# A change to a kernel

A Trainium2 kernel in raw Bass. Each change is traced through the code before it is run; then its result is given, and at the end why.

## The inputs

From the reference program:

~~~python
kernel_name = 'mk_macaron_d2_jaxref_r4_281ae0'
~~~

The reference program's inputs, by name, type and shape:

~~~text
L0_attn_x: float32 [16, 512, 256]
L0_attn_Wqkv: float32 [3, 768, 256]
L0_attn_bqkv: float32 [3, 768]
L0_attn_Wout: float32 [3, 256, 256]
L0_attn_bout: float32 [3, 256]
L0_ffn_W_up: float32 [1024, 256]
L0_ffn_W_down: float32 [256, 1024]
L0_ffn_W_q: float32 [512, 256]
L0_ffn_keys: float32 [4, 64, 2, 64]
L0_ffn_down_embed: float32 [1024, 256]
L0_ffn_up_embed: float32 [1024, 256]
L1_attn_Wq: float32 [256, 256]
L1_attn_Wk: float32 [256, 256]
L1_attn_Wv: float32 [256, 256]
L1_ffn_W_r: float32 [256, 256]
L1_ffn_W_k: float32 [256, 256]
L1_ffn_W_v: float32 [256, 256]
L1_ffn_mu_r: float32 [256]
L1_ffn_mu_k: float32 [256]
~~~

## The kernel

This version passes the check below. Parts that the changes do not touch are left out, as marked.

~~~python
import itertools
from contextlib import ExitStack
import numpy as np
import concourse.bass as bass
from concourse import mybir
from concourse.alu_op_type import AluOpType as ALU
ACT = mybir.ActivationFunctionType
AX = mybir.AxisListType
F32 = mybir.dt.float32
F32R = mybir.dt.float32r
P = 128
B, S, D = 16, 512, 256
N = B * S
DC = D // P
# ... lines 15 to 17 left out
        self.group, self.step, self.unroll = group + step // unroll if step // unroll else group, step % unroll, unroll
# ... lines 19 to 22 left out
    def exists(self, first=0, last=None):
        if not isinstance(self.group, int):
            return True
        n = self.group * self.unroll + self.step
        return n >= first and (last is None or n < last)
# ... lines 28 to 33 left out
        self.sem, self.marks, self.inc = sem, marks, inc
    def mark(self, instruction, name=None):
        assert name is None or name in self.marks
        instruction.then_inc(self.sem, self.inc)
    def wait(self, engine, turn, name=None, alone=False):
        at = self.marks.index(name) + 1 if name else len(self.marks)
        n = len(self.marks) * self.inc
        engine.wait_ge(self.sem, turn.times(n, at * self.inc))
        if alone:
            engine.nop(nofuse=True)
# ... lines 44 to 57 left out
    def sbuf(self, name, *shape, dt=F32):
        return self.ctx.enter_context(self.nc.sbuf_tensor(f"{self.name}_{name}", [P, *shape], dt))
    def psum(self, name, *shape):
        return self.ctx.enter_context(self.nc.psum_tensor(f"{self.name}_{name}", [P, *shape], F32))
    def sem(self, name):
        return self.ctx.enter_context(self.nc.semaphore(f"{self.name}_{name}"))
    def track(self, name, *marks, inc=1):
        return Track(self.sem(name), *(marks or (name,)), inc=inc)
def matmul_split(pe, out, lhs, rhs, start, stop):
    (lh, ll), (rh, rl) = lhs, rhs
    pe.matmul(out, lh, rl, start=start, stop=False)
    pe.matmul(out, ll, rh, start=False, stop=False)
    return pe.matmul(out, lh, rh, start=False, stop=stop)
class Norm:
    def __init__(self, m, tiles, x_of, half):
        self.tiles, self.x_of, self.half = tiles, x_of, half
        self.bs, self.mv = m.sbuf("bs", 2, tiles, 6), m.sbuf("mv", 2, tiles, 2)
        self.ve, self.rstd = m.sbuf("ve", 2, tiles), m.sbuf("rstd", 2, tiles)
        self.d_ln = m.track("d_ln", "bn", "mv")
        self.g_ln = m.track("g_ln", "ve", "rstd")
        self.d_h = m.track("d_h")
    def statistics(self, dve, t):
        k, x = t.step % 2, self.x_of(t)
        for v in range(self.tiles):
            last = dve.bn_stats(self.bs[:, k, v, :], x[:, v, :])
        self.d_ln.mark(last, "bn")
        self.d_ln.wait(dve, t, "bn", alone=True)
        for v in range(self.tiles):
            last = dve.bn_aggr(self.mv[:, k, v, :], self.bs[:, k, v, :])
        self.d_ln.mark(last, "mv")
    def root(self, pool, t):
        k = t.step % 2
        self.d_ln.wait(pool, t, "mv", alone=True)
        self.g_ln.mark(pool.tensor_scalar(self.ve[:, k, :], self.mv[:, k, :, 1], EPS, None, ALU.add), "ve")
        self.g_ln.wait(pool, t, "ve")
        self.g_ln.mark(pool.tensor_tensor(self.rstd[:, k, :], self.ve[:, k, :],
                                          self.half[:, 0:1].to_broadcast([P, self.tiles]), ALU.pow), "rstd")
    def scale(self, dve, t, h):
        k, x = t.step % 2, self.x_of(t)
        self.g_ln.wait(dve, t, "rstd")
        for v in range(self.tiles):
            last = dve.tensor_scalar(h[:, v, :], x[:, v, :], self.mv[:, k, v, 0:1],
                                     self.rstd[:, k, v:v + 1], ALU.subtract, ALU.mult)
        self.d_h.mark(last)
def slot_wait(e, tracks, t):
    k = len(tracks)
    e.wait_ge(tracks[t.step % k].sem, t.group * (16 * (t.unroll // k)) + 16 * (t.step // k + 1))
def row_tiles(a, t):
    return a[t.rows(S), :].rearrange("(v p) d -> p v d", p=P)
HEADS, KEYS, TOP = 4, 64, 8
# ... lines 108 to 110 left out
V = 2
EC = EXPERTS // P
HALF = EC // 2
def expert_ffn(nc, name, src, dst, w):
    with ExitStack() as ctx:
        m = Memory(nc, ctx, name)
        ws = [m.sbuf(f"ws{k}", DC, 2 * HEADS * KEYS, dt=F32R) for k in "hl"]
# ... lines 118 to 121 left out
        ident, half = m.sbuf("ident", P), m.sbuf("half", 1)
        xt = [m.sbuf(f"xt{k}", V, D) for k in range(4)]
        yt = [m.sbuf(f"yt{k}", V, D) for k in range(2)]
        h = m.sbuf("h", V, D)
        hT = [[m.sbuf(f"hT{r}{k}", DC, V * P, dt=F32R) for k in "hl"] for r in range(4)]
# ... lines 127 to 139 left out
        raw = [q[0][:, n, :] for n in range(2 * DC)]
# ... lines 141 to 147 left out
        s_id, s_q, s_e, s_z, s_fold, s_ws, s_hi, s_lo = (
            m.sem(k) for k in ("s_id", "s_q", "s_e", "s_z", "s_fold", "s_ws", "s_hi", "s_lo"))
        s_ld = [m.track(f"s_ld{k}", inc=16) for k in range(4)]
        s_st = [m.track(f"s_st{k}", inc=16) for k in range(2)]
        norm = Norm(m, V, lambda t: xt[t.step % 4], half)
        shift, a_h = m.sbuf("shift", 2, 2, V), m.track("a_h")
        g_shift = m.track("g_shift", "product", "shift")
        t_hT, a_hT, d_hT = m.track("t_hT"), m.track("a_hT"), m.track("d_hT")
        t_sim = m.track("t_sim", "0", "1")
        a_sim = m.track("a_sim", "0", "1")
        parts = [f"{v}{hd}" for v in range(V) for hd in range(HEADS)]
# ... lines 159 to 174 left out
        d_out = m.track("d_out", "0", "1")
        count, unroll = N // (V * P), 16
        rows = lambda a, t: a[t.rows(V * P), :].rearrange("(v p) d -> p v d", p=P)
        first, end = Turn(0, 0, unroll), Turn(count // unroll - 1, unroll - 1, unroll)
        with nc.Block() as block:
            @block.sync
            def _(sp):
                def load(t):
                    k = t.step % 4
                    sp.dma_start(xt[k][:], rows(src, t)).then_inc(s_ld[k].sem, 16)
                def store(t):
                    k = t.step % 2
                    d_out.wait(sp, t, "1")
                    sp.dma_start(rows(dst, t), yt[k][:]).then_inc(s_st[k].sem, 16)
# ... lines 189 to 195 left out
                for n, (k, t, c) in enumerate(split):
                    sp.dma_start(raw[n], w[k][c * P:(c + 1) * P, :]).then_inc(s_raw[n], 16)
# ... lines 198 to 202 left out
                def step(t):
                    if (t - 1).exists():
                        store(t - 1)
                    if (t + 3).exists(last=count):
                        load(t + 3)
                turns(sp, count, unroll, step)
                store(end)
                for k in range(2):
                    sp.wait_ge(s_st[k].sem, 16 * (count // 2))
            @block.gpsimd
            def _(pool):
# ... lines 214 to 230 left out
                def summed(t, v, k):
                    a_silu.wait(pool, t, f"back{v}" if k else f"front{v}")
# ... lines 233 to 238 left out
                def clamps(t, v):
                    d_mask.wait(pool, t, f"{v}tail")
                    g_tail.wait(pool, t, f"scale{v}")
                    g_tail.mark(pool.tensor_tensor(u8[:, v], u8[:, v], tail[:, v], ALU.mult), f"use{v}")
                def root(t):
                    k = t.step % 2
                    norm.root(pool, t)
                    norm.g_ln.wait(pool, t, "rstd")
                    g_shift.mark(pool.tensor_tensor(shift[:, k, 0, :], norm.mv[:, k, :, 0], norm.rstd[:, k, :], ALU.mult), "product")
                    g_shift.wait(pool, t, "product", alone=True)
                    g_shift.mark(pool.tensor_scalar(shift[:, k, 1, :], shift[:, k, 0, :], -1.0, None, ALU.mult), "shift")
                pool.wait_ge(s_z, 2)
# ... lines 251 to 283 left out
            def _(pe):
                def turn_h(t):
                    a_h.wait(pe, t)
# ... lines 287 to 293 left out
                def similar(t, v):
                    if v == 0:
                        a_hT.wait(pe, t)
# ... lines 297 to 339 left out
                def dense(t, v):
                    if v:
                        d_out.wait(pe, t, "0")
                    else:
                        a_hid.wait(pe, t, "3")
                        if (t - 1).exists():
                            d_out.wait(pe, t - 1, "1")
# ... lines 347 to 360 left out
                pe.wait_ge(s_id, 16)
# ... lines 362 to 365 left out
                pe.wait_ge(s_lo, DC)
# ... lines 367 to 369 left out
                pe.wait_ge(s_lo, 2 * DC)
# ... lines 371 to 406 left out
            def _(act):
                def normed(t):
                    k = t.step % 2
                    g_shift.wait(act, t)
                    slot_wait(act, s_ld, t)
                    if (t - 1).exists():
                        t_hT.wait(act, t - 1)
                    for v in range(V):
                        last = act.activation(h[:, v, :], xt[t.step % 4][:, v, :], ACT.Identity,
                                              bias=shift[:, k, 1, v:v + 1], scale=norm.rstd[:, k, v:v + 1])
                    a_h.mark(last)
                def turn_h(t):
                    t_hT.wait(act, t)
                    a_hT.mark(act.copy(hT[t.step % 4][0][:].rearrange("p c n -> p (c n)"), p_sim[:]))
# ... lines 421 to 433 left out
                def exps(t, v, heads):
                    d_top.wait(act, t, f"negm{v}")
                    for hd in heads:
                        g_grid.wait(act, t, f"{v}{hd}")
                        a_exp.mark(act.activation(grid[v][:, hd, :], grid[v][:, hd, :], ACT.Exp,
                                                  bias=negm[:, v, hd:hd + 1]), f"{v}{hd}")
                def turned(t, v, k):
                    t_wT.wait(act, t, f"{v}{k}")
                    if (t - 1).exists():
                        t_out.wait(act, t - 1, str(v))
                    a_wT.mark(act.copy(wT[v][:, k * HALF:(k + 1) * HALF, :], p_wT[:]), f"{v}{k}")
# ... lines 445 to 471 left out
                def upper(n):
                    k, t, c = split[n]
                    act.wait_ge(s_raw[n], 16)
                    act.copy(t[0][:, c, :], raw[n]).then_inc(s_hi, 1)
# ... lines 476 to 478 left out
                act.copy(ws[0][:].rearrange("p c n -> p (c n)"), p_dot[:]).then_inc(s_ws, 1)
# ... lines 480 to 514 left out
            def _(dve):
                def front(t):
                    slot_wait(dve, s_ld, t)
                    norm.statistics(dve, t)
                def turned(t):
                    a_hT.wait(dve, t)
                    x = hT[t.step % 4]
                    d_hT.mark(dve.tensor_tensor(x[1][:].rearrange("p c n -> p (c n)"), p_sim[:],
                                                x[0][:].rearrange("p c n -> p (c n)").bitcast(F32),
                                                ALU.subtract))
                def maxes(t, v, picks):
                    if picks[0] == 0:
                        a_sim.wait(dve, t, str(v), alone=True)
# ... lines 528 to 537 left out
                def best(t, v):
                    g_cand.wait(dve, t, str(v), alone=True)
                    if (t - 1).exists():
                        a_te.wait(dve, t - 1, str(v), alone=True)
# ... lines 542 to 549 left out
                def inverse(t, v):
                    a_te.wait(dve, t, str(v))
                    d_rz.mark(dve.tensor_reduce(z[:, v, :], te[:, v, :, 0:TOP], AX.X, ALU.add), f"z{v}")
                    d_rz.wait(dve, t, f"z{v}")
                    d_rz.mark(dve.reciprocal(rz[:, v, :], z[:, v, :]), f"rz{v}")
                def mask(t, v, hd):
# ... lines 556 to 564 left out
                    d_mask.mark(dve.scalar_tensor_tensor(out=p_u[:], in0=grid[v][:, hd, :],
                                                         scalar=te[:, v, hd, TOP - 1:TOP], in1=p_dot[:],
                                                         op0=ALU.is_ge, op1=ALU.mult), f"{v}{hd}")
                def weigh(t, v, hd):
# ... lines 569 to 571 left out
                    d_mul.mark(dve.scalar_tensor_tensor(out=q[v][:, hd, :], in0=p_u[:],
                                                        scalar=rz[:, v, hd:hd + 1], in1=grid[v][:, hd, :],
                                                        op0=ALU.mult, op1=ALU.mult), f"{v}{hd}")
                def tail_dots(t, v):
                    for hd in range(HEADS):
                        last = dve.scalar_tensor_tensor(
                            out=u8[:, v, hd, :], in0=te[:, v, hd, TOP:], scalar=te[:, v, hd, TOP - 1:TOP],
                            in1=p_dot[:, EXPERTS - 1:EXPERTS].to_broadcast([P, TOP]), op0=ALU.is_ge, op1=ALU.mult)
                    d_mask.mark(last, f"{v}tail")
                def output(t, v):
                    t_out.wait(dve, t, str(v))
                    if v == 0 and (t - 2).exists():
                        slot_wait(dve, s_st, t - 2)
                    d_out.mark(dve.scalar_tensor_tensor(
                        out=yt[t.step % 2][:, v, :], in0=p_y[:, v, :], scalar=0.5,
                        in1=xt[t.step % 4][:, v, :], op0=ALU.mult, op1=ALU.add), str(v))
                def lower(n):
                    k, t, c = split[n]
                    dve.wait_ge(s_hi, n + 1)
                    dve.tensor_tensor(t[1][:, c, :], raw[n], t[0][:, c, :].bitcast(F32), ALU.subtract).then_inc(s_lo, 1)
                dve.memset(kt, 0.0).then_inc(s_z, 1)
                dve.memset(half[:], -0.5).then_inc(s_z, 1)
                front(first)
                turned(first)
                dve.wait_ge(s_ws, 1)
                dve.tensor_tensor(ws[1][:].rearrange("p c n -> p (c n)"), p_dot[:],
                                  ws[0][:].rearrange("p c n -> p (c n)").bitcast(F32), ALU.subtract).then_inc(s_ws, 1)
                lower(0)
                lower(1)
                front(first + 1)
                maxes(first, 0, range(3 * HEADS))
                best(first, 0)
                lower(2)
                lower(3)
                maxes(first, 1, range(3 * HEADS))
                best(first, 1)
                front(first + 2)
                turned(first + 1)
                inverse(first, 0)
                def step(t):
                    before, after, later = (t - 1).exists(), (t + 1).exists(last=count), (t + 2).exists(last=count)
                    for v in range(V):
                        mask(t, v, 0)
                        if before:
                            output(t - 1, v)
                        weigh(t, v, 0)
                        if after:
                            maxes(t + 1, v, range(0, 3))
                        mask(t, v, 1)
                        if after:
                            maxes(t + 1, v, range(3, 5))
                        weigh(t, v, 1)
                        if after:
                            maxes(t + 1, v, range(5, 8))
                        mask(t, v, 2)
                        if after:
                            maxes(t + 1, v, range(8, 10))
                        weigh(t, v, 2)
                        if after:
                            maxes(t + 1, v, range(10, 12))
                        mask(t, v, 3)
                        tail_dots(t, v)
                        weigh(t, v, 3)
                        if after:
                            best(t + 1, v)
                        if v == 0:
                            inverse(t, 1)
                    if later:
                        turned(t + 2)
                    if (t + 3).exists(last=count):
                        front(t + 3)
                    if after:
                        inverse(t + 1, 0)
                turns(dve, count, unroll, step)
                output(end, 0)
                output(end, 1)
def channel_mix(nc, name, src, dst, w):
# ... lines 649 to 826 stand in the diff
SEGS = S // P
BRANCH_WEIGHT = float(np.float32(1) / np.float32(3))
def dilated_attention(nc, name, src, dst, w):
    with ExitStack() as ctx:
        m = Memory(nc, ctx, name)
        UR = BR * SEGS
        QUAD = 4
        ROWS = 8
        AHEAD = SEGS + 1
        EARLY = SEGS - 1
        wq, wk, wv = ([[m.sbuf(f"w{n}{br}{k}", DC, D, dt=F32R) for k in "hl"] for br in range(BR)] for n in "qkv")
        wo = m.sbuf("wo", BR, DC, D)
        bq, bk, bv = (m.sbuf(k, BR, DC) for k in ("bq", "bk", "bv"))
        par, qs = m.sbuf("par", 2), m.sbuf("qs", 2)
        bqs = m.sbuf("bqs", 2, BR, DC)
        spread = m.sbuf("spread", DC, P)
        bvr = m.sbuf("bvr", BR, DC, P)
        bo, bos = m.sbuf("bo", BR, D), m.sbuf("bos", 3, D)
        ident, half = m.sbuf("ident", P), m.sbuf("half", 1)
        xt = [m.sbuf(f"xt{k}", SEGS, D) for k in range(2)]
        xb = [m.sbuf(f"xb{k}", SEGS, D) for k in range(2)]
        yt = [m.sbuf(f"yt{k}", SEGS, D) for k in range(2)]
        h = m.sbuf("h", SEGS, D)
        hT = [[m.sbuf(f"hT{r}{k}", DC, S, dt=F32R) for k in "hl"] for r in range(2)]
        qz = [m.sbuf(f"qz{br}", DC, 2, S) for br in range(BR)]
        kT = [m.sbuf(f"kT{br}", DC, S) for br in range(BR)]
        va = [m.sbuf(f"va{br}", SEGS, MH // 2, 4, HD) for br in range(BR)]
        mneg = m.sbuf("mneg", QUAD, QUAD)
        z = [m.sbuf(f"z{k}", QUAD, QUAD) for k in range(2)]
        rz = m.sbuf("rz", SLOT)
        rzT = m.sbuf("rzT", P)
        ex = [m.sbuf(f"ex{k}", QUAD, QUAD, P) for k in range(2)]
        exT = [m.sbuf(f"exT{k}", QUAD, QUAD, P) for k in range(2)]
        rep = m.sbuf("rep", DC, P)
        raw = [ex[n // 2][:].rearrange("p i n q -> p (i n q)")[:, n % 2 * BR * DC * D:(n % 2 + 1) * BR * DC * D]
               .rearrange("p (r c d) -> p r c d", r=BR, c=DC) for n in range(3)]
        split = (("aq", wq), ("ak", wk), ("av", wv))
        oT = [[m.sbuf(f"oT{r}{br}", DC, S) for br in range(BR)] for r in range(2)]
# ... lines 865 to 868 left out
        p_v, p_rep = p_vr[:, 0, :], p_vr[:, 1, :].rearrange("p (c n) -> p c n", c=DC)
        p_o = p_ox[:, 0, :].rearrange("p (c n) -> p c n", c=DC)
        p_y, p_h = p_ox[:, 1, 0:P], p_ox[:, 1, P:2 * P]
        s_w, s_id, s_c, s_b = m.sem("s_w"), m.sem("s_id"), m.sem("s_c"), m.sem("s_b")
        rows, units = B, B * UR
        s_raw = [m.sem(f"s_raw{n}") for n in range(3)]
        s_hi, s_lo, s_p = m.sem("s_hi"), m.sem("s_lo"), m.sem("s_p")
        SETUP = 4
        quads = [str(b) for b in range(QUAD)]
        s_ld = [m.track(f"s_ld{k}", inc=16) for k in range(2)]
        s_st = [m.track(f"s_st{k}", inc=16) for k in range(2)]
        norm = Norm(m, SEGS, lambda r: xt[r.step % 2], half)
        g_xb = m.track("g_xb")
        parts = [str(b) for b in range(UR)]
        t_hT, d_hi, d_hT = (m.track(k, *parts) for k in ("t_hT", "d_hi", "d_hT"))
        t_qk, a_qk, t_v, a_v = (m.track(k) for k in ("t_qk", "a_qk", "t_v", "a_v"))
# ... lines 885 to 887 left out
        t_y, d_y = m.track("t_y", *parts), m.track("d_y", *parts)
        row_of = lambda t: Turn(t.group, t.step // UR, ROWS)
        ur_of = lambda t: t.step % UR
        first_unit, first_row = Turn(0, 0, ROWS * UR), Turn(0, 0, ROWS)
        last_unit = Turn(units // (ROWS * UR) - 1, ROWS * UR - 1, ROWS * UR)
        last_row = Turn(rows // ROWS - 1, ROWS - 1, ROWS)
# ... lines 894 to 911 left out
        with nc.Block() as block:
            @block.sync
            def _(sp):
                def load(r):
                    sp.dma_start(xt[r.step % 2][:], row_tiles(src, r)).then_inc(s_ld[r.step % 2].sem, 16)
                load(first_row)
                sp.dma_start(ident[:], w["ident"]).then_inc(s_id, 16)
                for n, (k, t) in enumerate(split):
                    sp.dma_start(raw[n], w[k].rearrange("r (c p) d -> p r c d", p=P)).then_inc(s_raw[n], 16)
                for t, k in ((bq, "abq"), (bk, "abk"), (bv, "abv"), (par, "parity")):
                    sp.dma_start(t[:], w[k]).then_inc(s_p, 16)
                load(first_row + 1)
                sp.dma_start(spread[0:SLOT], w["spread"]).then_inc(s_w, 16)
                sp.dma_start(bo[:].rearrange("p r d -> p (r d)"),
                             w["abo"].rearrange("(o r) d -> o (r d)", o=1).to_broadcast([P, BR * D])).then_inc(s_w, 16)
                sp.dma_start(wo[:], w["ao"].rearrange("r (c p) d -> p r c d", p=P)).then_inc(s_w, 16)
                def store(r):
                    d_y.wait(sp, r)
                    sp.dma_start(row_tiles(dst, r), yt[r.step % 2][:]).then_inc(s_st[r.step % 2].sem, 16)
                def step(r):
                    if (r + 2).exists(last=rows):
                        norm.d_h.wait(sp, r)
                        g_xb.wait(sp, r)
                        load(r + 2)
                    if (r - 1).exists():
                        store(r - 1)
                turns(sp, rows, ROWS, step)
                store(last_row)
                for k in range(2):
                    sp.wait_ge(s_st[k].sem, 16 * (rows // 2))
            @block.gpsimd
            def _(pool):
                pool.wait_ge(s_c, 1)
                def biased(r):
                    slot_wait(pool, s_ld, r)
                    if (r - 2).exists():
                        d_y.wait(pool, r - 2)
                    for v in range(SEGS):
                        last = pool.tensor_tensor(xb[r.step % 2][:, v, :], xt[r.step % 2][:, v, :], bos[:, 2, :], ALU.add)
                    g_xb.mark(last)
                def scale(r):
                    k = r.step % 2
                    norm.g_ln.wait(pool, r, "rstd", alone=True)
                    if (r - 1).exists():
                        t_hT.wait(pool, r - 1, "7", alone=True)
# ... lines 957 to 965 left out
                def step(t):
                    u, r = ur_of(t), row_of(t)
                    if u == 2 and (r + 2).exists(last=rows):
                        norm.root(pool, r + 2)
                        scale(r + 2)
                    if u == 7 and (r + 1).exists(last=rows):
                        biased(r + 1)
                turns(pool, units, ROWS * UR, step)
            @block.tensor
            def _(pe):
                pe.wait_ge(s_id, 16)
                def turn_h(r, b):
                    norm.d_h.wait(pe, r)
                    v, c = b // DC, b % DC
                    t_hT.mark(pe.transpose(p_h, h[:, v, c * P:(c + 1) * P], ident[:]), str(b))
# ... lines 981 to 1057 left out
                norm.d_h.wait(pe, first_row)
# ... lines 1059 to 1061 left out
                pe.wait_ge(s_lo, 3 * BR)
                for j in range(SEGS):
# ... lines 1064 to 1066 left out
                    if j == 1:
                        norm.d_h.wait(pe, first_row + 1)
# ... lines 1069 to 1073 left out
                pe.wait_ge(s_w, 16 * 3)
# ... lines 1075 to 1121 left out
            def _(act):
                def project(t):
# ... lines 1124 to 1126 left out
                    if j < DC:
                        for e in range(2):
                            last = act.activation(placed(qz[br][:, c, e, :], br), natural(p_pr[:], br), ACT.Identity,
                                                  bias=bqs[:, e, br, c:c + 1], scale=qs[:, e:e + 1])
                    else:
                        last = act.activation(placed(kT[br][:, c, :], br), natural(p_pr[:], br), ACT.Identity,
                                              bias=bk[:, br, c:c + 1])
                    a_qk.mark(last)
                def value(t):
                    br, j = ur_of(t) // SEGS, t.step % SEGS
                    t_v.wait(act, t)
                    a_v.mark(act.copy(va[br][:, j, :, 0:4:3, :], p_v.rearrange("p (h two d) -> p h two d", two=2, d=HD)))
                def exps(t, quads):
                    if quads[0] == 0 and (t - 2).exists():
                        t_ex.wait(act, t - 2, "3")
                    for i in quads:
                        d_max.wait(act, t, str(i))
                        for n in range(QUAD):
                            last = act.activation(ex[t.step % 2][:, i, n, :], p_s[i][:, n, :], ACT.Exp,
                                                  bias=mneg[:, i, n:n + 1], accum_out=z[t.step % 2][:, i, n:n + 1])
# ... lines 1147 to 1152 left out
                for n, (k, t) in enumerate(split):
                    act.wait_ge(s_raw[n], 16)
                    for br in range(BR):
                        act.copy(t[br][0][:], raw[n][:, br]).then_inc(s_hi, 1)
                for c in range(DC):
                    t_hT.wait(act, first_row, str((c + 1) * SEGS - 1))
                    act.copy(hT[0][0][:, c, :].rearrange("p (v n) -> p v n", n=P), p_s[c][:]).then_inc(d_hi.sem, SEGS)
# ... lines 1160 to 1177 left out
            def _(dve):
                dve.memset(half[:], -0.5).then_inc(s_c, 1)
# ... lines 1180 to 1183 left out
                def turn_h(r, b):
                    v, c = b // DC, b % DC
                    t_hT.wait(dve, r, str(b))
                    hi, lo = (x[:, c, v * P:(v + 1) * P] for x in hT[r.step % 2])
                    d_hi.mark(dve.tensor_copy(hi, p_h), str(b))
                    d_hi.wait(dve, r, str(b))
                    d_hT.mark(dve.tensor_tensor(lo, p_h, hi.bitcast(F32), ALU.subtract), str(b))
# ... lines 1191 to 1193 left out
                def turned(t, i):
                    t_ex.wait(dve, t, str(i))
                    if i == 0 and (t - 2).exists():
                        t_av.wait(dve, t - 2)
                    d_ex.mark(dve.tensor_copy(exT[t.step % 2][:, i, :, :], p_e[i][:]), str(i))
# ... lines 1199 to 1218 left out
                def put_out(r, b):
                    v, cols = b // 2, slice(b % 2 * P, (b % 2 + 1) * P)
                    t_y.wait(dve, r, str(b))
                    if b == 0:
                        g_xb.wait(dve, r)
                        if (r - 2).exists():
                            slot_wait(dve, s_st, r - 2)
                    d_y.mark(dve.scalar_tensor_tensor(out=yt[r.step % 2][:, v, cols], in0=p_y, scalar=BRANCH_WEIGHT,
                                                      in1=xb[r.step % 2][:, v, cols], op0=ALU.mult, op1=ALU.add), str(b))
                def evict(t):
                    u, r = ur_of(t), row_of(t)
                    next_row, part = part_of(t)
                    if next_row.exists(last=rows):
                        t_hT.wait(dve, next_row, str(part))
# ... lines 1233 to 1240 left out
                def statistics(r):
                    slot_wait(dve, s_ld, r)
                    norm.statistics(dve, r)
                def half_statistics(r, k):
                    slot_wait(dve, s_ld, r)
# ... lines 1246 to 1249 left out
                def means(r):
                    norm.d_ln.wait(dve, r, "bn", alone=True)
# ... lines 1252 to 1254 left out
                def lower(n):
                    dve.wait_ge(s_raw[n], 16)
                    for br in range(BR):
                        dve.wait_ge(s_hi, BR * n + br + 1)
                        dve.tensor_tensor(split[n][1][br][1][:], raw[n][:, br], split[n][1][br][0][:].bitcast(F32),
                                          ALU.subtract).then_inc(s_lo, 1)
# ... lines 1261 to 1264 left out
                dve.tensor_scalar(qs[:], par[:], HD ** -0.5, None, ALU.mult).then_inc(s_c, 1)
# ... lines 1266 to 1272 left out
                for c in range(DC):
                    d_hi.wait(dve, first_row, str((c + 1) * SEGS - 1))
                    hi, lo = (x[:, c, :].rearrange("p (v n) -> p v n", n=P) for x in hT[0])
                    dve.tensor_tensor(lo, p_s[c][:], hi.bitcast(F32), ALU.subtract).then_inc(d_hT.sem, SEGS)
                statistics(first_row + 1)
                t_hT.wait(dve, first_row + 1, str(SEGS - 1))
                hi, lo = (x[:, :, 0:2 * P].rearrange("p c (v n) -> p v c n", n=P) for x in hT[1])
# ... lines 1280 to 1283 left out
                for b in range(SEGS, UR - EARLY):
                    v, c = b // DC, b % DC
                    t_hT.wait(dve, first_row + 1, str(b))
                    hi, lo = (x[:, c, v * P:(v + 1) * P] for x in hT[1])
# ... lines 1288 to 1328 left out
NB = S // P
MASK = 2.0 ** 100
def batch_attention(nc, name, src, dst, w):
    with ExitStack() as ctx:
        m = Memory(nc, ctx, name)
        G, GB = 8, 2
        RING = 4
        AT = 6
        LATE = 4
# ... lines 1338 to 1342 left out
        ident, half = m.sbuf("ident", P), m.sbuf("half", 1)
# ... lines 1344 to 1346 left out
        xt = []
        norm = Norm(m, NB, lambda t: xt[t.step % 3], half)
        with ExitStack() as early:
# ... lines 1350 to 1354 left out
            wq, wk = ([e.sbuf(f"w{n}{k}", DC, D, dt=F32R) for k in "hl"] for n in "qk")
            e.sbuf("gap", DC, D)
            hT_lo = [e.sbuf(f"hT{k}l", DC, S, dt=F32R) for k in range(LATE)]
            wv = [e.sbuf(f"wv{k}", DC, D, dt=F32R) for k in "hl"]
        v_all = m.sbuf("v_all", B, NB, D)
        at = [m.sbuf(f"at{j}", B, P) for j in range(AT)]
        yt = [m.sbuf(f"yt{k}", GB, D) for k in range(2)]
        p_s = m.psum("p_s", B, P)
        p_o = m.psum("p_o", RING, GB, D)
        raw = [k_all[:, B - 1 - n, :, 0:D] for n in range(3)]
        hT = [(hT_hi[b], hT_lo[b % LATE]) for b in range(B)]
        p_tr, p_q = (p_s[:, 8 * k:8 * k + 8].rearrange("p (c x) s -> p c (x s)", c=DC) for k in range(2))
        p_k = p_o[:, 0:2].rearrange("p r g d -> p r (g d)")
        p_vs = [p_o[:, 2 * k:2 * k + 2].rearrange("p r g d -> p (r g) d") for k in (1, 0)]
        s_c, s_id, s_z = m.sem("s_c"), m.sem("s_id"), m.sem("s_z")
        s_w, s_hi, s_lo = m.sem("s_w"), m.sem("s_hi"), m.sem("s_lo")
        s_ld = [m.track(f"s_ld{k}", inc=16) for k in range(3)]
# ... lines 1372 to 1374 left out
        t_hT, a_hT, d_hT = m.track("t_hT"), m.track("a_hT"), m.track("d_hT")
        t_q, t_k, t_v = m.track("t_q"), m.track("t_k"), m.track("t_v")
        a_q, a_k = m.track("a_q", "row", "block"), m.track("a_k")
# ... lines 1378 to 1386 left out
        at_ = lambda n: Turn(0, n, 64)
# ... lines 1388 to 1399 left out
                def load(n):
                    sp.dma_start(xt[n % 3][:], row_tiles(src, Turn(0, n, 64))).then_inc(s_ld[n % 3].sem, 16)
# ... lines 1402 to 1448 left out
                def turn_h(n):
                    norm.d_h.wait(pe, at_(n))
                    if n:
                        d_hT.wait(pe, at_(n - 1))
                    for v in range(NB):
                        for c in range(DC):
                            last = pe.transpose(p_tr[:, c, v * P:(v + 1) * P], h[:, v, c * P:(c + 1) * P], ident[:])
                    t_hT.mark(last)
# ... lines 1457 to 1566 left out
                def turned(n):
                    t_hT.wait(act, at_(n))
                    a_hT.mark(act.copy(hT[n][0][:], p_tr))
                def weight(n, hi):
                    act.wait_ge(s_w, 16 * 3)
                    act.copy(hi[:], raw[n]).then_inc(s_hi, 1)
# ... lines 1573 to 1630 left out
                def front(n):
                    t = at_(n)
                    slot_wait(dve, s_ld, t)
                    norm.statistics(dve, t)
                    if n:
                        t_hT.wait(dve, at_(n - 1))
                    norm.scale(dve, t, h)
                def weight(n, ws):
                    dve.wait_ge(s_hi, n + 1)
                    dve.tensor_tensor(ws[1][:], raw[n], ws[0][:].bitcast(F32), ALU.subtract).then_inc(s_lo, 1)
                def turned(n):
                    a_hT.wait(dve, at_(n))
                    d_hT.mark(dve.tensor_tensor(hT[n][1][:], p_tr, hT[n][0][:].bitcast(F32), ALU.subtract))
# ... lines 1644 to 1697 left out
                def output(qb, some):
                    for g in some:
                        n = group_of[qb, g]
                        t_o.wait(dve, at_(n))
                        dve.wait_ge(s_x[n % 2], 16 * (n // 2 + 1))
                        if n >= 2:
                            dve.wait_ge(s_y[n % 2], 16 * (n // 2))
                        d_y.mark(dve.tensor_tensor(yt[n % 2][:], p_o[:, n % RING], xo[n % 2][:], ALU.add))
# ... lines 1706 to 1728 left out
    src = x
    for n, (stage, name) in enumerate(stages):
        dst = out if n == len(stages) - 1 else nc.dram_tensor(f"x_{name}", (N, D), F32, kind="Internal").ap()
        stage(nc, name, src, dst, w)
        src = dst
# ... lines 1734 to 1738 left out
    qkv, bias = i["L0_attn_Wqkv"][:BR], i["L0_attn_bqkv"][:BR]
# ... lines 1740 to 1771 left out
~~~

## The check

Each version is built for the chip and then run in the instruction-level simulator with its race detector on. The run must end, and the outputs must be finite and agree with the reference within bounds. A version can fail by a data race, a semaphore race, a deadlock, NaN or inf, wrong values, a read of memory that it has not written, or a refusal by the build. The simulator fills memory that was never written with NaN and refuses most reads of bytes that still belong to an earlier tile.

## Change 1, to the kernel above

~~~diff
--- before.py
+++ after.py
@@ -649,178 +649,252 @@
     with ExitStack() as ctx:
         m = Memory(nc, ctx, name)
         T = S // P
-        wr, wk, wv = (m.sbuf(k, DC, D) for k in ("wr", "wk", "wv"))
-        mu = m.sbuf("mu", 2, DC)
+        wr, wk = ([m.sbuf(f"w{n}{k}", DC, D, dt=F32R) for k in "hl"] for n in "rk")
+        raw = [m.sbuf(f"raw{n}", DC, D) for n in range(2)]
+        wv = m.sbuf("wv", DC, D)
+        mu, rest = m.sbuf("mu", 2, DC), m.sbuf("rest", 2, DC)
         ident, half = m.sbuf("ident", P), m.sbuf("half", 1)
-        xt = [m.sbuf(f"xt{k}", T, D) for k in range(4)]
+        xt = [m.sbuf(f"xt{k}", T, D) for k in range(5)]
         yt = [m.sbuf(f"yt{k}", T, D) for k in range(2)]
         h = m.sbuf("h", T, D)
-        hT = m.sbuf("hT", DC, 1 + S)
-        diff = m.sbuf("diff", DC, S)
-        xr, xk = ([m.sbuf(f"{n}{k}", DC, S) for k in range(2)] for n in ("xr", "xk"))
-        rs, ks, rk = m.sbuf("rs", T, D), m.sbuf("ks", DC, S), m.sbuf("rk", T, D)
+        shift = m.sbuf("shift", 2, 2, T)
+        old = [m.sbuf(f"old{n}", DC, S) for n in "kr"]
+        mix = [[m.sbuf(f"x{n}{k}", DC, S) for k in range(2)] for n in "kr"]
+        parts = [[[m.sbuf(f"x{n}{k}{p}", DC, S, dt=F32R) for p in "hl"] for k in range(2)] for n in "kr"]
+        relu = m.sbuf("relu", DC, S)
+        ks = [m.sbuf(f"ks{k}", DC, S) for k in range(2)]
+        rs = [m.sbuf(f"rs{k}", T, D) for k in range(2)]
+        rk = m.sbuf("rk", T, D)
         p_tr, p_k = m.psum("p_tr", DC, S), m.psum("p_k", DC, S)
         p_r, p_v = m.psum("p_r", T, D), m.psum("p_v", T, D)
-        s_w, s_id, s_z = m.sem("s_w"), m.sem("s_id"), m.sem("s_z")
-        s_ld = [m.track(f"s_ld{k}", inc=16) for k in range(4)]
+        s_w, s_mu, s_id, s_z = m.sem("s_w"), m.sem("s_mu"), m.sem("s_id"), m.sem("s_z")
+        s_hi, s_lo = m.sem("s_hi"), m.sem("s_lo")
+        s_ld = [m.track(f"s_ld{k}", inc=16) for k in range(5)]
         s_st = [m.track(f"s_st{k}", inc=16) for k in range(2)]
-        norm = Norm(m, T, lambda t: xt[t.step % 4], half)
-        t_hT, a_hT = m.track("t_hT"), m.track("a_hT")
-        d_mix = m.track("d_mix", "diff", "xk", "xr")
+        norm = Norm(m, T, lambda t: xt[t.step % 5], half)
+        g_shift = m.track("g_shift", "product", "shift")
+        a_h, t_hT = m.track("a_h"), m.track("t_hT")
+        a_old, d_mix = m.track("a_old", "0", "1"), m.track("d_mix", "k", "r")
+        a_mix, g_mix = m.track("a_mix", "k", "r"), m.track("g_mix", "k", "r")
         t_k, t_r, t_v = m.track("t_k"), m.track("t_r"), m.track("t_v")
-        a_k = m.track("a_k", "relu", "square")
+        a_relu, d_ks = m.track("a_relu"), m.track("d_ks")
         a_r = m.track("a_r")
         d_out = m.track("d_out", "rk", "y")
-        count, unroll = B, 8
+        at_ = lambda n: Turn(0, n, 64)
         with nc.Block() as block:
             @block.sync
             def _(sp):
-                def load(t):
-                    sp.dma_start(xt[t.step % 4][:], row_tiles(src, t)).then_inc(s_ld[t.step % 4].sem, 16)
-                load(Turn(0, 0, unroll))
+                def load(n):
+                    sp.dma_start(xt[n % 5][:], row_tiles(src, at_(n))).then_inc(s_ld[n % 5].sem, 16)
+                def store(n):
+                    d_out.wait(sp, at_(n), "y")
+                    sp.dma_start(row_tiles(dst, at_(n)), yt[n % 2][:]).then_inc(s_st[n % 2].sem, 16)
+                load(0)
                 sp.dma_start(ident[:], w["ident"]).then_inc(s_id, 16)
-                for t, k in ((wr, "wr"), (wk, "wk"), (wv, "wv")):
-                    sp.dma_start(t[:], w[k].rearrange("(c p) d -> p c d", p=P)).then_inc(s_w, 16)
                 with nc.allow_non_contiguous_dma(reason="256 words, once"):
-                    for n, k in enumerate(("mu_r", "mu_k")):
-                        sp.dma_start(mu[:, n, :], w[k].rearrange("(c p) -> p c", p=P)).then_inc(s_w, 16)
-                def store(t):
-                    d_out.wait(sp, t, "y")
-                    sp.dma_start(row_tiles(dst, t), yt[t.step % 2][:]).then_inc(s_st[t.step % 2].sem, 16)
-                for n in range(1, 3):
-                    load(Turn(0, n, unroll))
-                def step(t):
-                    if (t - 1).exists():
-                        store(t - 1)
-                    if (t + 3).exists(last=count):
-                        load(t + 3)
-                turns(sp, count, unroll, step)
-                store(Turn(0, count - 1, unroll))
+                    for n, k in enumerate(("mu_k", "mu_r")):
+                        sp.dma_start(mu[:, n, :], w[k].rearrange("(c p) -> p c", p=P)).then_inc(s_mu, 16)
+                for n, k in enumerate(("wk", "wr", "wv")):
+                    sp.dma_start((raw + [wv])[n][:], w[k].rearrange("(c p) d -> p c d", p=P)).then_inc(s_w, 16)
+                for n in range(1, 5):
+                    load(n)
+                for n in range(B):
+                    store(n)
+                    if n + 5 < B:
+                        load(n + 5)
                 for k in range(2):
-                    sp.wait_ge(s_st[k].sem, 16 * (count // 2))
+                    sp.wait_ge(s_st[k].sem, 16 * (B // 2))
             @block.gpsimd
             def _(pool):
-                pool.wait_ge(s_z, 2)
-                norm.root(pool, Turn(0, 0, unroll))
-                norm.root(pool, Turn(0, 1, unroll))
-                def step(t):
-                    if (t + 2).exists(last=count):
-                        norm.root(pool, t + 2)
-                turns(pool, count, unroll, step)
+                def root(n):
+                    t, k = at_(n), n % 2
+                    norm.root(pool, t)
+                    norm.g_ln.wait(pool, t, "rstd")
+                    g_shift.mark(pool.tensor_tensor(shift[:, k, 0, :], norm.mv[:, k, :, 0], norm.rstd[:, k, :], ALU.mult), "product")
+                    g_shift.wait(pool, t, "product", alone=True)
+                    g_shift.mark(pool.tensor_scalar(shift[:, k, 1, :], shift[:, k, 0, :], -1.0, None, ALU.mult), "shift")
+                def lower(n, x, mark):
+                    a_mix.wait(pool, at_(n), mark)
+                    if n >= 2:
+                        (t_k if x == 0 else t_r).wait(pool, at_(n - 2))
+                    hi, lo = parts[x][n % 2]
+                    g_mix.mark(pool.tensor_tensor(lo[:], mix[x][n % 2][:], hi[:].bitcast(F32), ALU.subtract), mark)
+                pool.wait_ge(s_z, 1)
+                root(0)
+                root(1)
+                lower(0, 0, "k")
+                lower(0, 1, "r")
+                root(2)
+                for n in range(B):
+                    if n + 1 < B:
+                        lower(n + 1, 0, "k")
+                        lower(n + 1, 1, "r")
+                    if n + 3 < B:
+                        root(n + 3)
             @block.tensor
             def _(pe):
-                pe.wait_ge(s_id, 16)
-                def turn_h(t):
-                    norm.d_h.wait(pe, t)
-                    if (t - 1).exists():
-                        a_hT.wait(pe, t - 1)
+                def turn_h(n):
+                    a_h.wait(pe, at_(n))
+                    if n:
+                        d_mix.wait(pe, at_(n - 1))
                     for v in range(T):
                         for c in range(DC):
                             last = pe.transpose(p_tr[:, c, v * P:(v + 1) * P], h[:, v, c * P:(c + 1) * P], ident[:])
                     t_hT.mark(last)
-                def keys(t):
-                    d_mix.wait(pe, t, "xk")
-                    if (t - 1).exists():
-                        a_k.wait(pe, t - 1, "relu")
+                def keys(n):
+                    if n == 0:
+                        pe.wait_ge(s_lo, 1)
+                    g_mix.wait(pe, at_(n), "k")
+                    if n:
+                        d_ks.wait(pe, at_(n - 1))
                     for i in range(DC):
                         for c in range(DC):
-                            last = pe.matmul(p_k[:, i, :], wk[:, c, i * P:(i + 1) * P], xk[t.step % 2][:, c, :],
-                                             start=c == 0, stop=c == DC - 1)
+                            last = matmul_split(pe, p_k[:, i, :], [a[:, c, i * P:(i + 1) * P] for a in wk],
+                                                [a[:, c, :] for a in parts[0][n % 2]], c == 0, c == DC - 1)
                     t_k.mark(last)
-                def receptance(t):
-                    d_mix.wait(pe, t, "xr")
-                    if (t - 1).exists():
-                        a_r.wait(pe, t - 1)
+                def receptance(n):
+                    if n == 0:
+                        pe.wait_ge(s_lo, 2)
+                    g_mix.wait(pe, at_(n), "r")
+                    if n:
+                        a_r.wait(pe, at_(n - 1))
                     for v in range(T):
                         for c in range(DC):
-                            last = pe.matmul(p_r[:, v, :], xr[t.step % 2][:, c, v * P:(v + 1) * P], wr[:, c, :],
-                                             start=c == 0, stop=c == DC - 1)
+                            last = matmul_split(pe, p_r[:, v, :], [a[:, c, v * P:(v + 1) * P] for a in parts[1][n % 2]],
+                                                [a[:, c, :] for a in wr], c == 0, c == DC - 1)
                     t_r.mark(last)
-                def values(t):
-                    a_k.wait(pe, t, "square")
-                    if (t - 1).exists():
-                        d_out.wait(pe, t - 1, "rk")
+                def values(n):
+                    d_ks.wait(pe, at_(n))
+                    if n:
+                        d_out.wait(pe, at_(n - 1), "rk")
                     for v in range(T):
                         for c in range(DC):
-                            last = pe.matmul(p_v[:, v, :], ks[:, c, v * P:(v + 1) * P], wv[:, c, :],
+                            last = pe.matmul(p_v[:, v, :], ks[n % 2][:, c, v * P:(v + 1) * P], wv[:, c, :],
                                              start=c == 0, stop=c == DC - 1)
                     t_v.mark(last)
-                turn_h(Turn(0, 0, unroll))
-                pe.wait_ge(s_w, 16 * 5)
-                def step(t):
-                    if (t + 1).exists(last=count):
-                        turn_h(t + 1)
-                    keys(t)
-                    receptance(t)
-                    values(t)
-                turns(pe, count, unroll, step)
+                pe.wait_ge(s_id, 16)
+                turn_h(0)
+                turn_h(1)
+                for n in range(B):
+                    keys(n)
+                    if n:
+                        values(n - 1)
+                    receptance(n)
+                    if n + 2 < B:
+                        turn_h(n + 2)
+                values(B - 1)
             @block.scalar
             def _(act):
-                act.wait_ge(s_z, 1)
-                def turned(t):
-                    t_hT.wait(act, t)
-                    if (t - 1).exists():
-                        d_mix.wait(act, t - 1, "xr")
-                    a_hT.mark(act.copy(hT[:, :, 1:], p_tr[:]))
-                turned(Turn(0, 0, unroll))
-                def step(t):
-                    if (t + 1).exists(last=count):
-                        turned(t + 1)
-                    t_k.wait(act, t)
-                    if (t - 1).exists():
-                        t_v.wait(act, t - 1)
-                    a_k.mark(act.activation(ks[:], p_k[:], ACT.Relu), "relu")
-                    a_k.wait(act, t, "relu")
-                    a_k.mark(act.activation(ks[:], ks[:], ACT.Square), "square")
-                    t_r.wait(act, t)
-                    if (t - 1).exists():
-                        d_out.wait(act, t - 1, "rk")
-                    a_r.mark(act.activation(rs[:], p_r[:], ACT.Sigmoid))
-                turns(act, count, unroll, step)
+                def scale(n):
+                    g_shift.wait(act, at_(n))
+                    if n:
+                        t_hT.wait(act, at_(n - 1))
+                    for v in range(T):
+                        last = act.activation(h[:, v, :], xt[n % 5][:, v, :], ACT.Identity,
+                                              bias=shift[:, n % 2, 1, v:v + 1], scale=norm.rstd[:, n % 2, v:v + 1])
+                    a_h.mark(last)
+                def former(n):
+                    t_hT.wait(act, at_(n))
+                    if n:
+                        d_mix.wait(act, at_(n - 1))
+                    for c in range(DC):
+                        for x in range(2):
+                            last = act.activation(old[x][:, c, 1:], p_tr[:, c, 0:S - 1], ACT.Copy, scale=rest[:, x, c:c + 1])
+                        a_old.mark(last, str(c))
+                def upper(n, x, mark):
+                    d_mix.wait(act, at_(n), mark)
+                    if n >= 2:
+                        (t_k if x == 0 else t_r).wait(act, at_(n - 2))
+                    a_mix.mark(act.copy(parts[x][n % 2][0][:], mix[x][n % 2][:]), mark)
+                def rectify(n):
+                    t_k.wait(act, at_(n))
+                    if n:
+                        d_ks.wait(act, at_(n - 1))
+                    a_relu.mark(act.activation(relu[:], p_k[:], ACT.Relu))
+                def sigmoid(n):
+                    t_r.wait(act, at_(n))
+                    if n >= 2:
+                        d_out.wait(act, at_(n - 2), "rk")
+                    a_r.mark(act.activation(rs[n % 2][:], p_r[:], ACT.Sigmoid))
+                def weight(n, ws):
+                    act.wait_ge(s_w, 16 * 3)
+                    act.copy(ws[0][:], raw[n][:]).then_inc(s_hi, 1)
+                scale(0)
+                weight(0, wk)
+                act.wait_ge(s_z, 5)
+                former(0)
+                scale(1)
+                upper(0, 0, "k")
+                weight(1, wr)
+                upper(0, 1, "r")
+                for n in range(B):
+                    if n + 1 < B:
+                        former(n + 1)
+                    if n:
+                        sigmoid(n - 1)
+                    rectify(n)
+                    if n + 1 < B:
+                        upper(n + 1, 0, "k")
+                        upper(n + 1, 1, "r")
+                    if n + 2 < B:
+                        scale(n + 2)
+                sigmoid(B - 1)
             @block.vector
             def _(dve):
-                dve.memset(hT[:, :, 0:1], 0.0).then_inc(s_z, 1)
                 dve.memset(half[:], -0.5).then_inc(s_z, 1)
-                def mix(t):
-                    a_hT.wait(dve, t)
-                    d_mix.mark(dve.tensor_tensor(diff[:], hT[:, :, 1:], hT[:, :, 0:S], ALU.subtract), "diff")
-                    d_mix.wait(dve, t, "diff")
-                    for n, out, free, mark in ((1, xk, t_k, "xk"), (0, xr, t_r, "xr")):
-                        if (t - 2).exists():
-                            free.wait(dve, t - 2)
-                        for c in range(DC):
-                            last = dve.scalar_tensor_tensor(out=out[t.step % 2][:, c, :], in0=diff[:, c, :], scalar=mu[:, n, c:c + 1],
-                                                            in1=hT[:, c, 0:S], op0=ALU.mult, op1=ALU.add)
-                        d_mix.mark(last, mark)
-                def output(t):
-                    t_v.wait(dve, t)
-                    a_r.wait(dve, t)
-                    if (t - 1).exists():
-                        d_out.wait(dve, t - 1, "y")
-                    d_out.mark(dve.tensor_tensor(rk[:], p_v[:], rs[:], ALU.mult), "rk")
-                    d_out.wait(dve, t, "rk")
-                    if (t - 2).exists():
-                        slot_wait(dve, s_st, t - 2)
-                    d_out.mark(dve.scalar_tensor_tensor(
-                        out=yt[t.step % 2][:], in0=rk[:], scalar=0.5, in1=xt[t.step % 4][:],
-                        op0=ALU.mult, op1=ALU.add), "y")
-                def front(t):
-                    slot_wait(dve, s_ld, t)
-                    norm.statistics(dve, t)
-                    if (t - 1).exists():
-                        t_hT.wait(dve, t - 1)
-                    norm.scale(dve, t, h)
-                front(Turn(0, 0, unroll))
-                dve.wait_ge(s_w, 16 * 5)
-                mix(Turn(0, 0, unroll))
-                front(Turn(0, 1, unroll))
-                def step(t):
-                    if (t + 1).exists(last=count):
-                        mix(t + 1)
-                    if (t + 2).exists(last=count):
-                        front(t + 2)
-                    output(t)
-                turns(dve, count, unroll, step)
+                for x in range(2):
+                    dve.memset(old[x][:, :, 0:1], 0.0).then_inc(s_z, 1)
+                def front(n):
+                    slot_wait(dve, s_ld, at_(n))
+                    if n >= 2:
+                        a_h.wait(dve, at_(n - 2))
+                    norm.statistics(dve, at_(n))
+                def weight(n, ws):
+                    dve.wait_ge(s_hi, n + 1)
+                    dve.tensor_tensor(ws[1][:], raw[n][:], ws[0][:].bitcast(F32), ALU.subtract).then_inc(s_lo, 1)
+                def mixed(n):
+                    if n >= 2:
+                        g_mix.wait(dve, at_(n - 2))
+                    for c in range(DC):
+                        a_old.wait(dve, at_(n), str(c))
+                        for x, mark in enumerate("kr"):
+                            last = dve.scalar_tensor_tensor(out=mix[x][n % 2][:, c, :], in0=p_tr[:, c, :], scalar=mu[:, x, c:c + 1],
+                                                            in1=old[x][:, c, :], op0=ALU.mult, op1=ALU.add)
+                            if c == DC - 1:
+                                d_mix.mark(last, mark)
+                def square(n):
+                    a_relu.wait(dve, at_(n))
+                    if n >= 2:
+                        t_v.wait(dve, at_(n - 2))
+                    d_ks.mark(dve.tensor_tensor(ks[n % 2][:], relu[:], p_k[:], ALU.mult))
+                def output(n):
+                    t_v.wait(dve, at_(n))
+                    a_r.wait(dve, at_(n))
+                    if n:
+                        d_out.wait(dve, at_(n - 1), "y")
+                    d_out.mark(dve.scalar_tensor_tensor(out=rk[:], in0=p_v[:], scalar=0.5, in1=rs[n % 2][:],
+                                                        op0=ALU.mult, op1=ALU.mult), "rk")
+                    d_out.wait(dve, at_(n), "rk")
+                    if n >= 2:
+                        slot_wait(dve, s_st, at_(n - 2))
+                    d_out.mark(dve.tensor_tensor(yt[n % 2][:], rk[:], xt[n % 5][:], ALU.add), "y")
+                front(0)
+                dve.wait_ge(s_mu, 32)
+                dve.tensor_scalar(rest[:], mu[:], -1.0, 1.0, ALU.mult, ALU.add).then_inc(s_z, 2)
+                weight(0, wk)
+                front(1)
+                mixed(0)
+                weight(1, wr)
+                front(2)
+                for n in range(B):
+                    if n + 1 < B:
+                        mixed(n + 1)
+                    square(n)
+                    if n + 3 < B:
+                        front(n + 3)
+                    if n:
+                        output(n - 1)
+                output(B - 1)
 MH, HD = 16, D // 16
 SLOT = 32
 BR = 2
~~~

### Trace

1. The diff in order, all inside `channel_mix`.
- Weights: `wr`, `wk` become F32R hi/lo pairs; `raw[0..1]` stages them; `wv` stays F32; `rest` joins `mu`.
- Buffers: `xt` ring 4 to 5; `hT`, `diff` go; `shift`, `old` (k, r), `mix`, `parts` (hi/lo, 2 slots), `relu` come; `ks`, `rs` get 2 slots. PSUM tensors are unchanged.
- Semaphores: `s_mu`, `s_hi`, `s_lo`, `g_shift`, `a_h`, `a_old`, `a_mix`, `g_mix`, `a_relu`, `d_ks`; `a_hT`, `a_k` go.
- SP: static loop, `load(n + 5)` after `store(n)`.
- Pool: `root` with shift, `lower`. PE: split matmuls, `values(n - 1)` between `keys(n)` and `receptance(n)`.
- ACT: `scale`, `former`, `upper`, `rectify`, `sigmoid`, `weight`. DVE: `rest`, `mixed`, `square`, `output`, `weight`.

2. Space. `xt` is 20,480 bytes per partition, `parts` 8 × 4,096 = 32,768, `mix` 16,384, weights and raw 14,336, the `yt`, `ks`, `rs`, `old` pairs 8,192 each, `h`, `relu`, `rk` 4,096 each. The sum is near 130 KB, far under the limit. PSUM holds 4 tensors × 4,096 bytes = 8 banks, exactly the 16 KiB. Names such as `oldk`, `xk0`, `xk0h` are distinct.

3. Setup counters. `s_z` receives 1 (`half`), 1 + 1 (`old` column 0), 2 (`rest`), all from DVE: 5. Pool waits 1, which only the first increment in the queue supplies. ACT waits 5 before `former(0)`, so `rest` and both zero columns precede it. `rest` follows `dve.wait_ge(s_mu, 32)`, the full count of both `mu` loads. `s_w` reaches 48 from three DMAs and `act.wait_ge(s_w, 16 * 3)` takes the full count. `(raw + [wv])[n]` puts wk in `raw[0]` and wr in `raw[1]`, matching `weight(0, wk)` and `weight(1, wr)`.

4. Does PE read `wv` without its own wait? DMA, ACT wait at 48, ACT copy, `s_hi`, DVE subtract, `s_lo`, `pe.wait_ge(s_lo, 1)`: the chain orders all three loads and both halves of `wk`. `pe.wait_ge(s_lo, 2)` covers `wr`.

5. Norm. `at_(n)` is `Turn(0, n, 64)`, so the group stays 0; `slot_wait` with 5 tracks waits for 16 × (n // 5 + 1). For n = 5 that is 32 on `s_ld[0]`. ACT `scale(n)` reads `xt` with only `g_shift.wait`. The chain is DVE `slot_wait`, statistics, `d_ln`, Pool `root`, `g_shift`: ordered. Reuse of `mv`, `rstd`, `shift` slot n % 2: `a_h.wait(dve, at_(n - 2))` precedes `norm.statistics`, and Pool `root(n)` waits for `d_ln` of n, so ACT has finished with n - 2.

6. `xt` and `yt` reuse. `load(5)` follows SP's wait on `d_out` "y" of 0. That output is the last reader; `scale(0)` lies behind it through `a_h`, PE, `d_mix` and onward. `yt[n % 2]` is rewritten after `slot_wait(dve, s_st, at_(n - 2))`, a full multiple of 16. Final waits are 16 × 8 on each of two semaphores, which 8 stores each supply.

7. `h` and `p_tr`. `scale(n)` waits `t_hT` of n - 1. PE `turn_h(n)` waits `a_h` n and `d_mix` n - 1. ACT also read `p_tr` in `former(n - 1)`; it is behind `a_old` "0" and "1", both awaited by `mixed(n - 1)`.

8. Can ACT and DVE meet in one bank of `p_tr`? The Trainium skill's PSUM page makes even two reads in one bank and quadrant a collision. Each c slice is 512 × 4 = 2,048 bytes, one bank. DVE reads slice 0 after `a_old` "0", marked on the second of ACT's two reads of slice 0. Meanwhile ACT reads slice 1, another bank, and DVE touches that only after "1". No meeting.

9. `old` and the mix. `former(n)` overwrites columns 1 to 511 after full `d_mix` of n - 1. Column 0 is never rewritten. DVE's own memset of it reaches its reader through `s_z`, ACT, `a_old`, so the same-engine read is ordered too. Value: mu·h + (1 - mu)·h_prev, equal to the former diff·mu + h_prev; at column 0 both give mu·h. `mu` slot 0 is k in the load, in `rest` and in `enumerate("kr")`.

10. `mix` and `parts`. `mixed(n)` waits full `g_mix` of n - 2; Pool reached it after `a_mix`, so both readers are done. `upper` and `lower` each wait `t_k` or `t_r` of n - 2; that PE read lies after Pool's read of hi. `keys(n)` waits `g_mix` "k", which implies ACT's hi. Marks go k then r on every engine, so values 2n + 1 and 2n + 2 match.

11. `p_k`: ACT reads it, marks `a_relu`, then DVE `square` reads it; `keys(n + 1)` waits `d_ks` n. relu(k)·k equals relu(k)². `relu` is rewritten after `d_ks` n - 1, `ks[n % 2]` after `t_v` n - 2. `p_r` is guarded by `a_r` n - 1, `p_v` by `d_out` "rk" n - 1, `rs[n % 2]` by `d_out` "rk" n - 2, `rk` by "y" n - 1, and its read by `d_out.wait(dve, at_(n), "rk")`.

12. Accumulation. `p_r[:, v, :]` is 1 KiB, two per bank. `matmul_split` sets start only on the first of six matmuls, and v = 0 is finished before v = 1 clears the bits, so nothing partial is lost. (hi, lo) operands pair correctly: lh·rl, ll·rh, lh·rh.

13. Deadlock, prologue. DVE `front(0)` frees Pool `root(0)`, ACT `scale(0)`, PE `turn_h(0)`. `rest` is issued before DVE waits `s_hi`, so ACT's wait at 5 clears. `mixed(0)` needs `former(0)`; `turn_h(1)` needs `d_mix` 0 and `a_h` 1. DVE `weight(1)` needs ACT's `weight(1)`, which needs only `d_mix` 0 "k". `front(2)` needs `a_h` 0. All clear.

14. Trip n = 0: ACT `former(1)` needs `t_hT` 1, met; `rectify(0)` needs `keys(0)`; `scale(2)` needs `root(2)`, met. PE `turn_h(2)` needs `a_h` 2 and `d_mix` 1, neither behind it. Trip n = 2: `front(5)` needs `load(5)`, behind `output(0)` of DVE's trip 1; `square(2)` needs `t_v` 0 from PE's trip 1; `values(1)` needs `d_ks` 1 and `d_out` 0; `sigmoid(1)` needs `t_r` 1. General n: `front(n + 3)` needs `output(n - 2)`, one DVE trip back. `receptance(n)` needs `sigmoid(n - 1)`, which stands before `rectify(n)`. Last trip: `mixed(16)` and `lower(16, ...)` are skipped; `values(15)`, `sigmoid(15)`, `output(15)` stand after the loops with `d_ks` 15 and `t_r` 15 produced. No cycle.

15. Legality. Each DVE instruction has at most one PSUM tensor input (`p_tr`, `p_k` or `p_v`). Pool touches only SBUF. `ACT.Copy` takes a [P, 1] scale from `rest`; the Trainium skill's ScalarE page allows pointer operands for scale, though it notes special operand handling for Copy. Pool writes F32R through `tensor_tensor`, a 4-byte output; the Trainium skill does not say whether that is limited. Both remain small builder risks.

16. Weighing. No fault was found. The riskiest new access is DVE's read of `p_tr` while ACT still works on the other half; `a_old.wait(dve, at_(n), str(c))` with one bank per c closes it. What is left is the builder's view of Copy with a pointer scale and of Pool's F32R output. The forecast is a pass.

Verdict before the run: it passes the check (chance of passing: 86 in 100).

### Result

The version passed the check. It also gave the right result on a Trainium2 chip.

## Why change 1 passed

A near version failed with a data race:

~~~text
PsumBankConflict: PSUM bank conflict (core 0): DVE READ(c1_p_tr) and the earlier Activation READ(c1_p_tr) both use PSUM bank 0, partitions 0-31, and nothing orders them: the earlier instruction is Activation instruction #5018 and engine DVE is only synchronized with Activation instructions through #5017.
Prior Instruction I-50284 : ACT Activation out=[dt.float32@c1_oldr_set+1:[[1024, 128], [1, 511]]] in=[dt.float32@c1_p_tr_set:[[1024, 128], [1, 511]], 0, dt.float32@c1_rest_set+2:[[4, 128], [1, 1]], 0] func=ActivationFunctionType.Copy 
[cut]
~~~

From that version to this one:

~~~diff
--- before.py
+++ after.py
@@ -675,5 +675,5 @@
         g_shift = m.track("g_shift", "product", "shift")
         a_h, t_hT = m.track("a_h"), m.track("t_hT")
-        a_old, d_mix = m.track("a_old", "k", "r"), m.track("d_mix", "k", "r")
+        a_old, d_mix = m.track("a_old", "0", "1"), m.track("d_mix", "k", "r")
         a_mix, g_mix = m.track("a_mix", "k", "r"), m.track("g_mix", "k", "r")
         t_k, t_r, t_v = m.track("t_k"), m.track("t_r"), m.track("t_v")
@@ -796,10 +796,10 @@
                 def former(n):
                     t_hT.wait(act, at_(n))
-                    for x, mark in enumerate("kr"):
-                        if n:
-                            d_mix.wait(act, at_(n - 1), mark)
-                        for c in range(DC):
+                    if n:
+                        d_mix.wait(act, at_(n - 1))
+                    for c in range(DC):
+                        for x in range(2):
                             last = act.activation(old[x][:, c, 1:], p_tr[:, c, 0:S - 1], ACT.Copy, scale=rest[:, x, c:c + 1])
-                        a_old.mark(last, mark)
+                        a_old.mark(last, str(c))
                 def upper(n, x, mark):
                     d_mix.wait(act, at_(n), mark)
@@ -854,12 +854,13 @@
                     dve.tensor_tensor(ws[1][:], raw[n][:], ws[0][:].bitcast(F32), ALU.subtract).then_inc(s_lo, 1)
                 def mixed(n):
-                    for x, mark in enumerate("kr"):
-                        a_old.wait(dve, at_(n), mark)
-                        if n >= 2:
-                            g_mix.wait(dve, at_(n - 2), mark)
-                        for c in range(DC):
+                    if n >= 2:
+                        g_mix.wait(dve, at_(n - 2))
+                    for c in range(DC):
+                        a_old.wait(dve, at_(n), str(c))
+                        for x, mark in enumerate("kr"):
                             last = dve.scalar_tensor_tensor(out=mix[x][n % 2][:, c, :], in0=p_tr[:, c, :], scalar=mu[:, x, c:c + 1],
                                                             in1=old[x][:, c, :], op0=ALU.mult, op1=ALU.add)
-                        d_mix.mark(last, mark)
+                            if c == DC - 1:
+                                d_mix.mark(last, mark)
                 def square(n):
                     a_relu.wait(dve, at_(n))
~~~

The risky place is `p_tr`, read by both ACT in `former` and DVE in `mixed`. Its slice `[:, c, :]` is 512 fp32, 2,048 bytes, so each `c` fills one bank. ACT now does both `old` reads of one `c` before `a_old.mark(last, str(c))`, and DVE touches that `c` only after `a_old.wait(dve, at_(n), str(c))`. While DVE reads bank 0, the only part of `p_tr` that ACT can be reading is bank 1. `former(n)` waits for the full `d_mix` of n - 1 before it reads again.

The near version ordered by operand: mark "k" came after both slices of the first pass, then the "r" pass went back to slice 0. DVE, released by "k", read slice 0 at the same time. The message names that pair: an Activation writing `c1_oldr_set` from `c1_p_tr_set`, I-50284, bank 0, partitions 0-31, and DVE synchronized only through #5017, one short of #5018. Both accesses are reads. The deciding rule, that two engines may not be in one bank and quadrant at once even for reads, is in the message and on the Trainium skill's PSUM page, which agree. The passing version ran right in the simulator and on the chip; the near version's chip run is not run.

The trace in hindsight. The forecast was right, decided by step 8, which named read against read, one bank per `c`, and the mark on the second read of slice 0. Step 13 is false where it says ACT's `weight(1)` "needs only `d_mix` 0 "k"": it also waits `s_w` at 48 and stands behind `scale(1)`, which needs `g_shift` 1 and `t_hT` 0. Those are supplied without it, so the no-cycle finding stands. Step 15 left two builder doubts, Copy with a pointer scale and Pool writing F32R; the pass settles both for this build and the chip run.

To carry over. When two engines read one PSUM tensor in several passes, check that each semaphore mark follows the first engine's last access to that bank, not its last access for one output; the Trainium skill counts read against read as a collision.
